# A change to a kernel

A Trainium2 kernel in raw Bass. Each change is traced through the code before it is run; then its result is given, and at the end why.

## The inputs

The reference program's inputs, by name, type and shape:

~~~text
x: float32 [3125, 256]
src: int32 [50000]
dst: int32 [50000]
L0_gnn_weight1: float32 [256, 256]
L1_gnn_eps: float32 []
L1_gnn_W1: float32 [256, 512]
L1_gnn_b1: float32 [512]
L1_gnn_g1: float32 [512]
L1_gnn_beta1: float32 [512]
L1_gnn_W2: float32 [512, 1024]
L1_gnn_b2: float32 [1024]
L1_gnn_g2: float32 [1024]
L1_gnn_beta2: float32 [1024]
L1_gnn_W3: float32 [1024, 512]
L1_gnn_b3: float32 [512]
L1_gnn_g3: float32 [512]
L1_gnn_beta3: float32 [512]
L1_gnn_W4: float32 [512, 256]
L1_gnn_b4: float32 [256]
~~~

## The kernel

This version passes the check below. Parts that the changes do not touch are left out, as marked.

~~~python
import concourse.bass as bass
from concourse import mybir
from contextlib import ExitStack
def gnn_two_layer_program(nc, x, src, dst, W0, eps, W1, b1, g1, be1, W2, b2, g2, be2, W3, b3, g3, be3, W4, b4, out):
    f32, f32r, f16, i32 = mybir.dt.float32, mybir.dt.float32r, mybir.dt.float16, mybir.dt.int32
    ALU, ACT, AX = mybir.AluOpType, mybir.ActivationFunctionType, mybir.AxisListType
    N, D = x.shape
    E = src.shape[0]
    P = 128
    FULL = N // P
    REST = N - FULL * P
    NT = FULL + 1
    CW = 512
    QT = CW // P
    NC = FULL // QT
    TW = 64
    EP = 98
    ET = 4
    ROW = ET * P
    TILES = EP * ET
    EFULL = E // ROW
    ELEFT = E - EFULL * ROW
    WIN = 14
    KEYS = NT * WIN
    AW = 3168
    AW32 = AW // 2
    EDGE_HI = N - 20
    BANKS = 8
    RING = 8
    NWIN = (NC * CW + TW) // WIN
    SLOTS = 4
    UNSPLIT = 2.0 ** -11
    SPLIT = 2.0 ** 11
    LN_EPS = BN_EPS = 1e-5
    FAR = 1.0e6
    H1, H2, H3 = W1.shape[1], W2.shape[1], W3.shape[1]
    DK, K1, K2, K3 = D // P, H1 // P, H2 // P, H3 // P
    STATS = NC + 2
    ctx = ExitStack()
    with ctx:
        def sb(stack, name, shape, dt):
            return stack.enter_context(nc.sbuf_tensor(name, shape, dt))
        def sem(name):
            return ctx.enter_context(nc.semaphore(name))
        ident = sb(ctx, "ident", [P, P], f32)
        ident16 = sb(ctx, "ident16", [P, P], f16)
# ... lines 47 to 49 left out
        epsc = sb(ctx, "epsc", [P, 6], f32)
        w0 = sb(ctx, "w0", [P, DK, D], f32)
        b4row = sb(ctx, "b4row", [P, D], f32)
        bias = {1: sb(ctx, "bias1", [P, K1], f32), 2: sb(ctx, "bias2", [P, K2], f32), 3: sb(ctx, "bias3", [P, K3], f32)}
        gamma = {1: sb(ctx, "gamma1", [P, K1], f32), 2: sb(ctx, "gamma2", [P, K2], f32), 3: sb(ctx, "gamma3", [P, K3], f32)}
        beta = {1: sb(ctx, "beta1t", [P, K1], f32), 2: sb(ctx, "beta2t", [P, K2], f32), 3: sb(ctx, "beta3t", [P, K3], f32)}
        stats = sb(ctx, "stats", [P, K2, STATS, 6], f32)
# ... lines 57 to 60 left out
        ln_st = sb(ctx, "ln_st", [P, NT, 6], f32)
        ln_mv = sb(ctx, "ln_mv", [P, NT, 2], f32)
        ln_tmp = sb(ctx, "ln_tmp", [P, 4, NT], f32)
# ... lines 64 to 67 left out
        counts = sb(graph, "counts", [P, NT, AW], f16)
        feat = sb(graph, "feat", [P, NT, 2 * D], f16)
        build = ExitStack()
# ... lines 71 to 76 left out
        t_key = sb(build, "t_key", [P, TILES], f32)
        t_b = sb(build, "t_b", [P, TILES], f32)
        t_carry = sb(build, "t_carry", [P, TILES], f32)
        t_a16 = sb(build, "t_a16", [P, TILES], f32)
        t_dst = sb(build, "t_dst", [P, TILES], f32)
        base_i = sb(build, "base_i", [1, TILES // 4 + 4, 8], i32)
        build.close()
        conv = ExitStack()
        xt = sb(conv, "xt", [P, QT, D], f32)
        hp = sb(conv, "hp", [P, QT, D], f32)
        hl = sb(conv, "hl", [P, QT, 2 * D], f16)
        u = sb(conv, "u", [P, DK, CW], f32)
        w1 = sb(conv, "w1", [P, DK, H1], f32)
# ... lines 90 to 116 left out
        ps = [ctx.enter_context(nc.psum_tensor(f"ps{i}", [P, CW], f32)) for i in range(8)]
        base_dram = nc.dram_tensor("base_dram", (2, TILES), f32, kind="Internal").ap()
        feat_dram = nc.dram_tensor("feat_dram", (NT * P, 2 * D), f16, kind="Internal").ap()
        x1_dram = nc.dram_tensor("x1_dram", (NT * P, D), f32, kind="Internal").ap()
        tiled = {n: a.rearrange("(t p) d -> p t d", p=P) for n, a in
                 (("feat", feat_dram), ("x1", x1_dram), ("x", x[0:FULL * P, :]), ("out", out[0:FULL * P, :]))}
        c32 = counts[:, :, :].bitcast(f32)
        ci32 = counts[:, :, :].bitcast(i32)
        XC = 1280
        xs = c32[:, :, XC:XC + D]
        O = WIN
        def edges(row):
            return c32[0:EP, row, O:O + ROW]
        def edges_i(row):
            return ci32[0:EP, row, O:O + ROW]
        base_rows = base_i[:, :, :].rearrange("p g t -> p (g t)")
        SRC, DST, AI, BI, AF, BF, DF = range(7)
# ... lines 134 to 138 left out
        def z(k, c, w=CW):
            if w == CW:
                return c32[:, 2 * k:2 * k + 2, bass.ds(c * (CW // 2), CW // 2)]
            return c32[:, 2 * k:2 * k + 2, NC * CW // 2:NC * CW // 2 + TW // 2]
        def two(ap, w):
            return ap.rearrange("p (a b) -> p a b", a=2)
        pads_set, edges_in, pool_ready = sem("pads_set"), sem("edges_in"), sem("pool_ready")
        x_in = [sem(f"x_in{g}") for g in range(5)]
        consts_in, eps_in = sem("consts_in"), sem("eps_in")
        dve_step, act_step, pool_step = sem("dve_step"), sem("act_step"), sem("pool_step")
        nat_ready, lohi_ready, lohi_out, rows_in = sem("nat_ready"), sem("lohi_ready"), sem("lohi_out"), sem("rows_in")
        transposed, tables_ready = sem("transposed"), sem("tables_ready")
        ln_var, ln_sd, ln_norm, ln_relu, feat_ready = sem("ln_var"), sem("ln_sd"), sem("ln_norm"), sem("ln_relu"), sem("feat_ready")
        self_ready = sem("self_ready")
        onehots, counts_done, window_out = sem("onehots"), sem("counts_done"), sem("window_out")
        g_step, g_onehots, g_used, g_window = sem("g_step"), sem("g_onehots"), sem("g_used"), sem("g_window")
        built = sem("built")
        agg = {l: sem(f"agg{l}") for l in (0, 1)}
        u_out = {l: sem(f"u_out{l}") for l in (0, 1)}
        lin = {l: sem(f"lin{l}") for l in (0, 1)}
        x1_done, x_tile_in, l0_step, var0, sd0, norm0 = (sem(n) for n in ("x1_done", "x_tile_in", "l0_step", "var0", "sd0", "norm0"))
        relu0, hi0, lo0, x1b_done, x1_out, feat_out = (sem(n) for n in ("relu0", "hi0", "lo0", "x1b_done", "x1_out", "feat_out"))
        tail_clear = sem("tail_clear")
        feat_in = [sem(f"feat_in{g}") for g in range(5)]
# ... lines 163 to 178 left out
        def wait_apart(eng, semaphore, value):
            eng.wait_ge(semaphore, value)
            eng.sem_inc(waits_apart, 1)
        POOL_SETUP = 10
        KIN = {2: K1, 3: K2, 4: K3}
        MOUT = {2: K2, 3: K3, 4: QT}
        xgroups = [(0, 6), (6, 12), (12, 18), (18, 24), (24, 25)]
        block = ctx.enter_context(nc.Block())
        @block.sync
        def _(sp):
# ... lines 189 to 197 left out
            sp.wait_ge(pool_ready, POOL_SETUP)
            sp.dma_start(base_b[:, 0:TILES], base_dram[0, :].partition_broadcast(P)).then_inc(rows_in, 16)
            sp.dma_start(high_r, base_dram[1:2, :]).then_inc(rows_in, 16)
            sp.sem_inc(x1_out, 16)
            sp.sem_inc(feat_out, 16)
            sp.wait_ge(built, 2)
            sp.dma_start(w1[:, :, :], W1.rearrange("(k p) n -> p k n", p=P)).then_inc(w1_in, 16)
            def load_x(c):
                sp.wait_ge(x1_out, 16 * c + 16)
                sp.dma_start(xt[:, :, :], tiled["x"][:, bass.ds(c * QT, QT), :]).then_inc(x_tile_in, 16)
            def store(c):
                sp.wait_ge(x1b_done, c + 1)
                sp.dma_start(tiled["x1"][:, bass.ds(c * QT, QT), :], xt[:, :, :]).then_inc(x1_out, 16)
                sp.wait_ge(lo0, c + 1)
                sp.dma_start(tiled["feat"][:, bass.ds(c * QT, QT), :], hl[:, :, :]).then_inc(feat_out, 16)
            with sp.Fori(0, NC) as c:
                load_x(c)
                store(c)
            sp.wait_ge(tail_clear, 1)
            sp.dma_start(xt[0:REST, 0, :], x[FULL * P:N, :]).then_inc(x_tile_in, 16)
            sp.wait_ge(x1b_done, NC + 1)
            sp.dma_start(x1_dram[FULL * P:FULL * P + TW, :], xt[0:TW, 0, :]).then_inc(x1_out, 16)
            sp.wait_ge(lo0, NC + 1)
            sp.dma_start(feat_dram[FULL * P:FULL * P + TW, :], hl[0:TW, 0, :]).then_inc(feat_out, 16)
            sp.wait_ge(feat_out, 16 * (NC + 2))
            sp.wait_ge(agg[0], 2 * (NC + 1))
            for g, (a, b) in enumerate(xgroups[:4]):
                sp.dma_start(feat[:, a:b, :], tiled["feat"][:, a:b, :]).then_inc(feat_in[g], 16)
            sp.dma_start(feat[0:TW, FULL, :], feat_dram[FULL * P:FULL * P + TW, :]).then_inc(feat_in[4], 16)
            sp.wait_ge(agg[1], 2 * (NC + 1))
            for k in range(K1):
                sp.dma_start(raw_w[2][:, k, :], W2[k * P:(k + 1) * P, :]).then_inc(w2_in[k], 16)
            sp.dma_start(raw_w[3][:, :, :], W3.rearrange("(k p) n -> p k n", p=P)).then_inc(w3_in, 16)
            sp.dma_start(w4[:, :, :], W4.rearrange("(k p) n -> p k n", p=P)).then_inc(w4_in, 16)
# ... lines 232 to 234 left out
            def x1_load(c, b, lead):
                sp.dma_start(x1t[:, b, :, :], tiled["x1"][:, bass.ds(c * QT, QT), :]).then_inc(x1_in[b], 16)
            sp.wait_ge(bn_ready[2], 1)
            x1_load(0, 0, 0)
            x1_load(1, 1, 0)
            with sp.Fori(0, NC // 2 - 1) as j:
                for b in range(2):
                    c = 2 * j + b
                    sp.wait_ge(o_done, QT * (c + 3))
                    sp.dma_start(tiled["out"][:, bass.ds(c * QT, QT), :], ot[:, b, :, :]).then_inc(o_sent[b], 16)
                    x1_load(c + 2, b, 0)
            for b in range(2):
                c = NC - 2 + b
                sp.wait_ge(o_done, QT * (c + 3))
                sp.dma_start(tiled["out"][:, c * QT:(c + 1) * QT, :], ot[:, b, :, :]).then_inc(o_sent[b], 16)
                if b == 0:
                    sp.dma_start(x1t[0:TW, 0, 0, :], x1_dram[FULL * P:FULL * P + TW, :]).then_inc(x1_in[0], 16)
            sp.wait_ge(o_done, QT * (NC + 2) + 1)
            sp.dma_start(out[FULL * P:N, :], ot[0:REST, 0, 0, :]).then_inc(o_sent[0], 16)
            sp.wait_ge(o_sent[0], 16 * (NC // 2 + 2))
            sp.wait_ge(o_sent[1], 16 * (NC // 2 + 1))
        @block.gpsimd
        def _(pool):
            pool.memset(edges_i(SRC), P * NT).then_inc(pads_set, 1)
            pool.memset(edges_i(DST), N - 1).then_inc(pads_set, 1)
            pool.memset(xs[:, FULL, :], 0.0).then_inc(pool_ready, 1)
            pool.memset(ident[:, :], 0.0).then_inc(pool_ready, 1)
            pool.memset(zero16[:, :], 0.0).then_inc(pool_ready, 1)
            pool.iota(iota_key[:, :], [[1, KEYS]], base=0, channel_multiplier=0, allow_small_or_imprecise_dtypes=True).then_inc(pool_ready, 1)
            pool.iota(iota_b[:, :], [[1, P]], base=0, channel_multiplier=0, allow_small_or_imprecise_dtypes=True).then_inc(pool_ready, 1)
            pool.iota(iota_a[:, :], [[WIN, NT]], base=0, channel_multiplier=0, allow_small_or_imprecise_dtypes=True).then_inc(pool_ready, 1)
            pool.wait_ge(pool_ready, 6)
            pool.affine_select(out=ident[:, :], in_=ident[:, :], compare_op=ALU.not_equal, fill=1.0,
                               base=0, pattern=[[-1, P]], channel_multiplier=1).then_inc(pool_ready, 1)
            pool.wait_ge(pool_ready, 7)
            pool.tensor_copy(ident16[:, :], ident[:, :]).then_inc(pool_ready, 1)
            pool.memset(counts[:, :, 0:WIN], 0.0).then_inc(pool_ready, 1)
            pool.memset(counts[:, :, EDGE_HI:AW], 0.0).then_inc(pool_ready, 1)
            pool.wait_ge(consts_in, 16 * 10)
            def add_b4(c, q, p):
                pool.wait_ge(relu0, c + 1)
                pool.tensor_tensor(xt[0:p, 0:q, :], xt[0:p, 0:q, :], b4row[0:p, :].unsqueeze(1).to_broadcast([p, q, D]),
                                   ALU.add).then_inc(x1b_done, 1)
            with pool.Fori(0, NC) as c:
                add_b4(c, QT, P)
            add_b4(NC, 1, TW)
            pool.wait_ge(w3_in, 16)
            for k in range(K2):
                pool.tensor_copy(hi_w[3][:, k, :], raw_w[3][:, k, :]).then_inc(w_hi[3], 1)
                pool.wait_ge(w_hi[3], k + 1)
                pool.tensor_tensor(lo_w[3][:, k, :], raw_w[3][:, k, :], hi_w[3][:, k, :], ALU.subtract).then_inc(w_lo[3], 1)
        @block.scalar
        def _(act):
            for g, (a, b) in enumerate(xgroups[:4]):
                act.dma_start(xs[:, a:b, :], tiled["x"][:, a:b, :]).then_inc(x_in[g], 16)
            act.wait_ge(pool_ready, 1)
            act.dma_start(xs[0:REST, FULL, :], x[FULL * P:N, :]).then_inc(x_in[4], 16)
            act.dma_start(w0[:, :, :], W0.rearrange("(k p) n -> p k n", p=P)).then_inc(consts_in, 16)
            with nc.allow_non_contiguous_dma(reason="channel vectors, one value per partition"):
                for l, (b_, g_, be_) in {1: (b1, g1, be1), 2: (b2, g2, be2), 3: (b3, g3, be3)}.items():
                    for t, a in ((bias[l], b_), (gamma[l], g_), (beta[l], be_)):
                        act.dma_start(t[:, :], a.rearrange("(k p) -> p k", p=P)).then_inc(consts_in, 16)
                act.dma_start(b4row[:, :], b4.partition_broadcast(P)).then_inc(eps_in, 16)
                act.dma_start(epsc[:, 0:1], eps.partition_broadcast(P)).then_inc(eps_in, 16)
            act.wait_ge(ln_var, 1)
            act.activation(ln_tmp[:, 1, :], ln_tmp[:, 0, :], ACT.Sqrt).then_inc(ln_sd, 1)
            act.wait_ge(ln_norm, 1)
            n = 0
            for g in range(5):
                for s in range(5 * g, 5 * g + 5):
                    n += 1
                    act.activation(xs[:, s, :], xs[:, s, :], ACT.Relu, bias=ln_tmp[:, 3, s:s + 1], scale=ln_tmp[:, 2, s:s + 1]).then_inc(act_step, 1)
                act.wait_ge(act_step, n)
                act.activation(feat[:, 5 * g:5 * g + 5, 0:D], xs[:, 5 * g:5 * g + 5, :], ACT.Copy).then_inc(ln_relu, 1)
            act.sem_inc(window_out, 2 * BANKS)
            act.sem_inc(g_window, 1)
            act.wait_ge(tables_ready, 1)
            slow = act.value_load(flag_i[0:1, 0:1])
            with act.If(slow > 0):
                with act.Fori(0, NWIN) as w:
                    wait_apart(act, g_used, (w + 1) * TILES + RING)
                    act.activation(counts[:, :, bass.ds(w * WIN, WIN)], ps[0][:, 0:KEYS].rearrange("p (a w) -> p a w", w=WIN),
                                   ACT.Copy).then_inc(g_window, 1)
            with act.Else():
                with act.Fori(0, 2 * TILES, 2 * RING) as i:
                    for t0 in range(0, RING, 4):
                        _, firsts = nc.values_load_multi_w_load_instructions(
                            base_rows[0:1, bass.ds(i + 2 * t0, 4)], engines=(mybir.EngineType.Activation,), min_val=0, max_val=N - 1,
                            skip_runtime_bounds_check_because="a dst of the edge list")
                        for t, first in zip(range(t0, t0 + 4), firsts):
                            if t % 2 == 0:
                                wait_apart(act, counts_done, i + 2 * t + 4 + 2 * RING)
                            for n, (a0, a1) in enumerate(((0, NT // 2), (NT // 2, NT))):
                                act.wait_ge(window_out, i + 2 * t + 2 * BANKS - 1 + n)
                                act.activation(counts[:, a0:a1, bass.ds(first, WIN)],
                                               ps[t % BANKS][:, a0 * WIN:a1 * WIN].rearrange("p (a w) -> p a w", w=WIN),
                                               ACT.Copy).then_inc(window_out, 1)
            def sd_relu(c, q, p):
                act.wait_ge(var0, c + 1)
                act.activation(ln_tmp[0:p, 1, 0:q], ln_tmp[0:p, 0, 0:q], ACT.Sqrt).then_inc(sd0, 1)
                act.wait_ge(norm0, c + 1)
                for t in range(q):
                    ins = act.activation(hp[0:p, t, :], xt[0:p, t, :], ACT.Relu, bias=ln_tmp[0:p, 3, t:t + 1], scale=ln_tmp[0:p, 2, t:t + 1])
                ins.then_inc(relu0, 1)
                act.wait_ge(feat_out, 16 * c + 16)
                act.wait_ge(relu0, c + 1)
                act.activation(hl[0:p, 0:q, 0:D], hp[0:p, 0:q, :], ACT.Copy).then_inc(hi0, 1)
            with act.Fori(0, NC) as c:
                sd_relu(c, QT, P)
# ... lines 344 to 346 left out
            def z1_out(c, w):
                for m in range(K1):
                    wait_apart(act, lin[1], K1 * c + m + 1 + K1)
                    act.activation(z(m, c, w), two(ps[m][:, 0:w], w), ACT.Identity, bias=bias[1][:, m:m + 1]).then_inc(z_out[1], 1)
            with act.Fori(0, NC) as c:
                z1_out(c, CW)
            z1_out(NC, TW)
            def bn_root(l, m):
                act.wait_ge(bn_var[l], 1)
                act.activation(bn_tmp[:, 1, 0:m], bn_tmp[:, 0, 0:m], ACT.Sqrt).then_inc(bn_sd[l], 1)
                if l == 1:
                    for k in range(K1):
                        act.wait_ge(w2_in[k], 16)
                        act.activation(hi_w[2][:, k, :], raw_w[2][:, k, :], ACT.Copy).then_inc(w_hi[2], 1)
                act.wait_ge(bn_ready[l], 1)
            def exp_relu(l, c, w):
                for k in range(KIN[l]):
                    wait_apart(act, er_used[l], KIN[l] * c + k + 1)
                    act.activation(two(e_buf[:, k % 2, 0:w], w), z(k, c, w), ACT.Exp, bias=bn_shift[:, k:k + 1], scale=bn_scale[:, k:k + 1])
                    act.activation(two(r_buf[:, k % 2, 0:w], w), z(k, c, w), ACT.Relu, bias=bn_shift[:, k:k + 1], scale=bn_scale[:, k:k + 1]).then_inc(er[l], 1)
            def z_store(l, c, w, ms, bank):
                for m in ms:
                    if m == MOUT[l] - 1:
                        wait_apart(act, act_used[l], KIN[l] * (c + 1) + SLOTS)
                    else:
                        wait_apart(act, prod[l], (MOUT[l] - 1) * c + m + 1)
                    act.activation(z(m, c, w), two(ps[bank + m][:, 0:w], w), ACT.Identity, bias=bias[l][:, m:m + 1]).then_inc(z_out[l], 1)
            HALF = K2 // 2
            bn_root(1, K1)
# ... lines 376 to 402 left out
        def _(dve):
            steps = [0]
            def done(ins):
                steps[0] += 1
                ins.then_inc(dve_step, 1)
                dve.wait_ge(dve_step, steps[0])
            def mark(ins):
                steps[0] += 1
                ins.then_inc(dve_step, 1)
            def sync():
                dve.wait_ge(dve_step, steps[0])
            dve.wait_ge(edges_in, 16 * 6)
# ... lines 415 to 417 left out
            sync()
            dve.tensor_scalar(edges(AF), edges_i(AI), float(WIN), None, ALU.mult).then_inc(nat_ready, 1)
            dve.tensor_copy(edges(BF), edges_i(BI)).then_inc(nat_ready, 1)
            by_tile = edges(DF).rearrange("p (j e) -> p j e", e=P)
            dve.tensor_reduce(lohi[:, 0, :], by_tile, AX.X, ALU.min).then_inc(lohi_ready, 1)
            dve.tensor_reduce(lohi[:, 1, :], by_tile, AX.X, ALU.max).then_inc(lohi_ready, 1)
            for g, (a, b) in enumerate(xgroups):
                dve.wait_ge(x_in[g], 16)
                for s in range(a, b):
                    mark(dve.bn_stats(ln_st[:, s, :], xs[:, s, :]))
            sync()
            for s in range(NT):
                mark(dve.bn_aggr(ln_mv[:, s, :], ln_st[:, s, :]))
            sync()
            dve.tensor_scalar(ln_tmp[:, 0, :], ln_mv[:, :, 1], LN_EPS, None, ALU.add).then_inc(ln_var, 1)
            dve.wait_ge(transposed, 3)
            for bank, t in ((0, t_a16), (1, t_b), (2, t_dst)):
                mark(dve.tensor_copy(t[:, :].rearrange("q (p j) -> q j p", j=ET), ps[bank][:, 0:TILES].rearrange("q (j p) -> q j p", j=ET)))
            dve.wait_ge(ln_sd, 1)
            done(dve.reciprocal(ln_tmp[:, 2, :], ln_tmp[:, 1, :]))
            done(dve.tensor_scalar(ln_tmp[:, 2, :], ln_tmp[:, 2, :], SPLIT, None, ALU.mult))
            dve.scalar_tensor_tensor(ln_tmp[:, 3, :], ln_mv[:, :, 0], -1.0, ln_tmp[:, 2, :], op0=ALU.mult, op1=ALU.mult).then_inc(ln_norm, 1)
            dve.wait_ge(rows_in, 32)
            mark(dve.memset(base_b[:, TILES:TILES + 1], FAR))
            mark(dve.tensor_copy(base_i[:, 0:TILES // 4, 0:4], base_b[0:1, 0:TILES].rearrange("p (g t) -> p g t", t=4)))
            mark(dve.tensor_tensor(rel_t, t_dst[:, :], base_b[:, 0:TILES], ALU.subtract))
            mark(dve.memset(bad, 0.0))
            sync()
# ... lines 446 to 459 left out
            sync()
            done(dve.tensor_scalar(bad[:, 2, 0:TILES - 1], bad[:, 2, 0:TILES - 1], 1.0, None, ALU.is_lt))
            done(dve.tensor_reduce(flag_f[:, :], bad, AX.XY, ALU.add))
            done(dve.tensor_copy(flag_i[:, :], flag_f[:, :]))
            dve.memset(flag_f[:, :], 0.0).then_inc(tables_ready, 1)
            for g in range(5):
                dve.wait_ge(ln_relu, g + 1)
                dve.tensor_tensor(feat[:, 5 * g:5 * g + 5, D:2 * D], xs[:, 5 * g:5 * g + 5, :], feat[:, 5 * g:5 * g + 5, 0:D],
                                  ALU.subtract).then_inc(feat_ready, 1)
            dve.wait_ge(eps_in, 32)
            done(dve.tensor_scalar(epsc[:, 1:2], epsc[:, 0:1], 1.0, None, ALU.add))
            done(dve.tensor_scalar(self_hi[:, :], ident16[:, :], epsc[:, 1:2], None, ALU.mult))
            done(dve.scalar_tensor_tensor(self_lo[:, :], ident16[:, :], epsc[:, 1:2], self_hi[:, :], op0=ALU.mult, op1=ALU.subtract))
            dve.memset(epsc[:, 2:3], 0.0).then_inc(self_ready, 1)
            slow = dve.value_load(flag_i[0:1, 0:1])
            def one_hots(i, half, before, used, ready, carry):
                t0 = 4 * half
                if carry:
                    dve.wait_ge(used, 2 * (i * RING + t0 + 4))
                else:
                    dve.wait_ge(used, before + i * RING + t0 + 4)
                dve.tensor_tensor(oh_b[:, t0:t0 + 4, :], iota_b[:, :].unsqueeze(1).to_broadcast([P, 4, P]),
                                  t_b[:, bass.ds(i * RING + t0, 4)].unsqueeze(2).to_broadcast([P, 4, P]), ALU.is_equal)
                if carry:
                    dve.tensor_tensor(oh_carry[:, t0:t0 + 4, :], iota_a[:, :].unsqueeze(1).to_broadcast([P, 4, NT]),
                                      t_carry[:, bass.ds(i * RING + t0, 4)].unsqueeze(2).to_broadcast([P, 4, NT]), ALU.is_equal)
                for t in range(t0, t0 + 4):
                    dve.tensor_scalar(oh_key[:, t, :], iota_key[:, :], t_key[:, bass.ds(i * RING + t, 1)], None, ALU.is_equal).then_inc(ready, 1)
            with dve.If(slow > 0):
                GS = 6
                with dve.Fori(0, NWIN) as w:
                    dve.wait_ge(g_used, w * TILES + RING)
                    dve.tensor_scalar(t_carry[:, :], t_dst[:, :], 0.0, None, ALU.is_ge).then_inc(g_step, 1)
                    dve.tensor_tensor(t_key[:, :], t_a16[:, :], t_dst[:, :], ALU.add).then_inc(g_step, 1)
                    dve.wait_ge(g_step, w * GS + 2)
                    dve.scalar_tensor_tensor(t_carry[:, :], t_dst[:, :], float(WIN), t_carry[:, :], op0=ALU.is_lt, op1=ALU.mult).then_inc(g_step, 1)
                    dve.wait_ge(g_step, w * GS + 3)
                    dve.scalar_tensor_tensor(t_key[:, :], t_key[:, :], 1.0, t_carry[:, :], op0=ALU.add, op1=ALU.mult).then_inc(g_step, 1)
                    dve.wait_ge(g_step, w * GS + 4)
                    dve.tensor_scalar(t_key[:, :], t_key[:, :], -1.0, None, ALU.add).then_inc(g_step, 1)
                    dve.tensor_scalar(t_dst[:, :], t_dst[:, :], float(-WIN), None, ALU.add).then_inc(g_step, 1)
                    wait_apart(dve, g_step, w * GS + 6)
                    with dve.Fori(0, TILES // RING) as i:
                        for half in range(2):
                            one_hots(i, half, w * TILES, g_used, g_onehots, False)
            with dve.Else():
                with dve.Fori(0, TILES // RING) as i:
                    for half in range(2):
                        one_hots(i, half, 0, counts_done, onehots, True)
            dve.sem_inc(u_out[0], 2)
            dve.sem_inc(u_out[1], 2)
            dve.sem_inc(x1_done, QT)
            dve.sem_inc(stat_done[1], K1)
            def u_half(l, f, c, w):
                dve.wait_ge(lin[l], (QT if l == 0 else K1) * (c + 1))
                dve.wait_ge(agg[l], 2 * c + f + 1)
                dve.tensor_scalar(u[:, f, 0:w], ps[6 + f][:, 0:w], UNSPLIT, None, ALU.mult).then_inc(u_out[l], 1)
            dve.wait_ge(built, 1)
            S0 = 4
            def x1_norm(c, q, p):
                dve.wait_ge(x_tile_in, 16 * c + 16)
                for t in range(q):
                    dve.wait_ge(lin[0], QT * c + t + 1 + QT)
                    dve.scalar_tensor_tensor(xt[0:p, t, :], ps[t][0:p, 0:D], 0.0, xt[0:p, t, :], op0=ALU.max, op1=ALU.add).then_inc(x1_done, 1)
                dve.wait_ge(x1_done, QT * c + q + QT)
                for t in range(q):
                    ins = dve.bn_stats(ln_st[0:p, t, :], xt[0:p, t, :])
                ins.then_inc(l0_step, 1)
                wait_apart(dve, l0_step, S0 * c + 1)
                for t in range(q):
                    ins = dve.bn_aggr(ln_mv[0:p, t, :], ln_st[0:p, t, :])
                ins.then_inc(l0_step, 1)
                dve.wait_ge(l0_step, S0 * c + 2)
                dve.tensor_scalar(ln_tmp[0:p, 0, 0:q], ln_mv[0:p, 0:q, 1], LN_EPS, None, ALU.add).then_inc(var0, 1)
                dve.wait_ge(sd0, c + 1)
                dve.reciprocal(ln_tmp[0:p, 2, 0:q], ln_tmp[0:p, 1, 0:q]).then_inc(l0_step, 1)
                dve.wait_ge(l0_step, S0 * c + 3)
                dve.tensor_scalar(ln_tmp[0:p, 2, 0:q], ln_tmp[0:p, 2, 0:q], SPLIT, None, ALU.mult).then_inc(l0_step, 1)
                dve.wait_ge(l0_step, S0 * c + 4)
                dve.scalar_tensor_tensor(ln_tmp[0:p, 3, 0:q], ln_mv[0:p, 0:q, 0], -1.0, ln_tmp[0:p, 2, 0:q], op0=ALU.mult, op1=ALU.mult).then_inc(norm0, 1)
                dve.wait_ge(hi0, c + 1)
                dve.tensor_tensor(hl[0:p, 0:q, D:2 * D], hp[0:p, 0:q, :], hl[0:p, 0:q, 0:D], ALU.subtract).then_inc(lo0, 1)
            u_half(0, 0, 0, CW)
            u_half(0, 1, 0, CW)
# ... lines 544 to 553 left out
            def z_stats(l, c, w, ms, credit):
                for m in ms:
                    dve.wait_ge(z_out[l], credit + len_m[l] * c + m + 1)
                    if w == CW:
                        dve.bn_stats(stats[:, m, bass.ds(c, 1), :], z(m, c, w)).then_inc(stat_done[l], 1)
                    else:
                        tail = z(m, c, w)
                        dve.bn_stats(stats[:, m, NC, :], tail[:, 0, 0:TW // 2])
                        dve.bn_stats(stats[:, m, NC + 1, :], tail[:, 1, 0:REST - TW // 2]).then_inc(stat_done[l], 1)
            len_m = {1: K1, 2: K2, 3: K3}
            def bn_finish(l, m, credit):
                dve.wait_ge(stat_done[l], credit + m * (NC + 1))
                for t in range(m):
                    mark(dve.bn_aggr(bn_mv[:, t, :], stats[:, t, :, :].rearrange("p c s -> p (c s)")))
                sync()
                dve.tensor_scalar(bn_tmp[:, 0, 0:m], bn_mv[:, 0:m, 1], BN_EPS, None, ALU.add).then_inc(bn_var[l], 1)
                dve.wait_ge(bn_sd[l], 1)
                done(dve.reciprocal(bn_tmp[:, 2, 0:m], bn_tmp[:, 1, 0:m]))
                done(dve.tensor_tensor(bn_scale[:, 0:m], bn_tmp[:, 2, 0:m], gamma[l][:, 0:m], ALU.mult))
                done(dve.tensor_tensor(bn_tmp[:, 3, 0:m], bn_mv[:, 0:m, 0], bn_scale[:, 0:m], ALU.mult))
                dve.tensor_tensor(bn_shift[:, 0:m], beta[l][:, 0:m], bn_tmp[:, 3, 0:m], ALU.subtract).then_inc(bn_ready[l], 1)
            u_half(1, 0, 0, CW)
            u_half(1, 1, 0, CW)
# ... lines 577 to 586 left out
            def elu(l, c, w, split_weights=False):
                K = KIN[l]
                ring = K3 if l == 4 else SLOTS
                for k in range(K):
                    if split_weights:
                        dve.wait_ge(w_hi[2], k + 1)
                        dve.tensor_tensor(lo_w[2][:, k, :], raw_w[2][:, k, :], hi_w[2][:, k, :], ALU.subtract).then_inc(w_lo[2], 1)
                    dve.wait_ge(er[l], K * c + k + 1)
                    dve.scalar_tensor_tensor(t_buf[:, k % 2, 0:w], e_buf[:, k % 2, 0:w], 1.0, r_buf[:, k % 2, 0:w],
                                             op0=ALU.min, op1=ALU.add).then_inc(er_used[l], 1)
                    dve.wait_ge(act_used[l], K * c + k + 1)
                    dve.wait_ge(er_used[l], K * c + k + 1 + 2)
                    if l == 4:
                        dve.tensor_scalar(act_in[:, k, 0:w], t_buf[:, k % 2, 0:w], -1.0, None, ALU.add).then_inc(act_ready[l], 1)
                    else:
                        hi = act_hi[:, k % ring, 0:w]
                        dve.tensor_scalar(hi, t_buf[:, k % 2, 0:w], -1.0, None, ALU.add).then_inc(hi_ready[l], 1)
                        dve.wait_ge(hi_ready[l], K * c + k + 1)
                        dve.scalar_tensor_tensor(act_lo[:, k % ring, 0:w], t_buf[:, k % 2, 0:w], -1.0, hi,
                                                 op0=ALU.add, op1=ALU.subtract).then_inc(act_ready[l], 1)
            for l in (2, 3, 4):
                dve.sem_inc(er_used[l], 2)
            dve.sem_inc(o_done, 2 * QT)
            HALF = K2 // 2
# ... lines 611 to 628 left out
            def add_x1(c, b, n, p, q):
                dve.wait_ge(x1_in[b], 16 * n + 16)
                dve.wait_ge(o_sent[b], 16 * n + 16)
                for t in range(q):
                    if t == QT - 1:
                        dve.wait_ge(act_used[4], K3 * (c + 2))
                    elif q == 1:
                        dve.wait_ge(act_used[4], K3 * (c + 2))
                    else:
                        dve.wait_ge(prod[4], (QT - 1) * c + t + 1)
                    dve.tensor_tensor(ot[0:p, b, t, :], ps[4 * b + t][0:p, 0:D], x1t[0:p, b, t, :], ALU.add).then_inc(o_done, 1)
            elu(4, 0, CW)
            with dve.Fori(0, NC // 2 - 1) as j:
# ... lines 642 to 650 left out
        def _(pe):
# ... lines 652 to 662 left out
            def open_bank(bank):
                pe.matmul(ps[bank][:, 0:KEYS], zero16[:, :], iota_key[:, :], start=True, stop=False, skip_group_check=True)
            with pe.If(slow > 0):
                with pe.Fori(0, NWIN) as w:
                    pe.wait_ge(g_window, w + 1)
                    open_bank(0)
                    with pe.Fori(0, TILES // RING) as i:
                        for t in range(RING):
                            pe.wait_ge(g_onehots, w * TILES + i * RING + t + 1)
                            pe.matmul(ps[0][:, 0:KEYS], oh_b[:, t, :], oh_key[:, t, :], start=False, stop=True,
                                      skip_group_check=True).then_inc(g_used, 1)
                pe.wait_ge(g_window, NWIN + 1)
            with pe.Else():
                open_bank(0)
                with pe.Fori(0, TILES // RING) as i:
                    for t in range(RING):
                        if t % 2 == 0:
                            pe.wait_ge(onehots, i * RING + t + 2)
                            pe.wait_ge(window_out, 2 * (i * RING + t) + 6)
                        pe.matmul(ps[t % BANKS][:, 0:KEYS], oh_b[:, t, :], oh_key[:, t, :], start=False, stop=True,
# ... lines 683 to 717 left out
            def linear0(c, w):
                pe.wait_ge(u_out[0], 2 * c + 4)
                for q in range(max(1, w // P)):
                    p = min(P, w)
                    pe.wait_ge(x1_done, QT * c + q + 1)
                    for k in range(DK):
                        ins = pe.matmul(ps[q][0:p, 0:D], u[:, k, q * P:q * P + p], w0[:, k, :], start=(k == 0), stop=(k == DK - 1))
                    ins.then_inc(lin[0], 1)
            def linear1(c, w):
                pe.wait_ge(u_out[1], 2 * c + 4)
                for m in range(K1):
                    pe.wait_ge(z_out[1], K1 * c + m + 1)
                    for k in range(DK):
                        ins = pe.matmul(ps[m][:, 0:w], w1[:, k, m * P:(m + 1) * P], u[:, k, 0:w], start=(k == 0), stop=(k == DK - 1))
                    ins.then_inc(lin[1], 1)
# ... lines 733 to 750 left out
            def dense_chunk(l, c, w, ms, bank, first=False):
                K, M = KIN[l], MOUT[l]
# ... lines 753 to 767 left out
            def out_chunk(c, w, b, n):
                K = K3
# ... lines 770 to 801 left out
_INS = ['x', 'src', 'dst', 'L0_gnn_weight1', 'L1_gnn_eps', 'L1_gnn_W1', 'L1_gnn_b1', 'L1_gnn_g1', 'L1_gnn_beta1',
        'L1_gnn_W2', 'L1_gnn_b2', 'L1_gnn_g2', 'L1_gnn_beta2', 'L1_gnn_W3', 'L1_gnn_b3', 'L1_gnn_g3', 'L1_gnn_beta3',
        'L1_gnn_W4', 'L1_gnn_b4']
def kernel(**inputs):
# ... lines 806 to 811 left out
    for name in _INS:
        a = _np.ascontiguousarray(inputs[name])
        arrays[f"in_{name}_dram"] = a
        args.append(nc.dram_tensor(f"in_{name}_dram", a.shape, _mybir.dt.from_np(a.dtype), kind="ExternalInput").ap())
    args.append(nc.dram_tensor("out_0_dram", inputs["x"].shape, _mybir.dt.float32, kind="ExternalOutput").ap())
# ... lines 817 to 820 left out
~~~

## The check

Each version is built for the chip and then run in the instruction-level simulator with its race detector on. The run must end, and the outputs must be finite and agree with the reference within bounds. A version can fail by a data race, a semaphore race, a deadlock, NaN or inf, wrong values, a read of memory that it has not written, or a refusal by the build. The simulator fills memory that was never written with NaN and refuses most reads of bytes that still belong to an earlier tile.

## Change 1, to the kernel above

~~~diff
--- before.py
+++ after.py
@@ -27,6 +27,8 @@
     EDGE_HI = N - 20
     BANKS = 8
     RING = 8
+    LN_STEP = 8
+    X_READ = 20
     NWIN = (NC * CW + TW) // WIN
     SLOTS = 4
     UNSPLIT = 2.0 ** -11
@@ -80,6 +82,7 @@
         t_a16 = sb(build, "t_a16", [P, TILES], f32)
         t_dst = sb(build, "t_dst", [P, TILES], f32)
         base_i = sb(build, "base_i", [1, TILES // 4 + 4, 8], i32)
+        diag = sb(build, "diag", [P, P], f32)
         build.close()
         conv = ExitStack()
         xt = sb(conv, "xt", [P, QT, D], f32)
@@ -124,6 +127,7 @@
         ci32 = counts[:, :, :].bitcast(i32)
         XC = 1280
         xs = c32[:, :, XC:XC + D]
+        assert (X_READ * RING + 1) * WIN + WIN <= 2 * XC
         O = WIN
         def edges(row):
             return c32[0:EP, row, O:O + ROW]
@@ -148,7 +152,8 @@
         dve_step, act_step, pool_step = sem("dve_step"), sem("act_step"), sem("pool_step")
         nat_ready, lohi_ready, lohi_out, rows_in = sem("nat_ready"), sem("lohi_ready"), sem("lohi_out"), sem("rows_in")
         transposed, tables_ready = sem("transposed"), sem("tables_ready")
-        ln_var, ln_sd, ln_norm, ln_relu, feat_ready = sem("ln_var"), sem("ln_sd"), sem("ln_norm"), sem("ln_relu"), sem("feat_ready")
+        ln_stat, ln_aggr, ln_inv, ln_y, ln_hi, self_step = (sem(n) for n in ("ln_stat", "ln_aggr", "ln_inv", "ln_y", "ln_hi", "self_step"))
+        ln_var, ln_sd, ln_norm, feat_ready = sem("ln_var"), sem("ln_sd"), sem("ln_norm"), sem("feat_ready")
         self_ready = sem("self_ready")
         onehots, counts_done, window_out = sem("onehots"), sem("counts_done"), sem("window_out")
         g_step, g_onehots, g_used, g_window = sem("g_step"), sem("g_onehots"), sem("g_used"), sem("g_window")
@@ -201,6 +206,7 @@
             sp.sem_inc(x1_out, 16)
             sp.sem_inc(feat_out, 16)
             sp.wait_ge(built, 2)
+            sp.wait_ge(self_ready, 1)
             sp.dma_start(w1[:, :, :], W1.rearrange("(k p) n -> p k n", p=P)).then_inc(w1_in, 16)
             def load_x(c):
                 sp.wait_ge(x1_out, 16 * c + 16)
@@ -215,14 +221,15 @@
                 store(c)
             sp.wait_ge(tail_clear, 1)
             sp.dma_start(xt[0:REST, 0, :], x[FULL * P:N, :]).then_inc(x_tile_in, 16)
+            sp.wait_ge(agg[0], 2 * (NC + 1))
+            sp.wait_ge(feat_out, 16 * (NC + 1))
+            for g, (a, b) in enumerate(xgroups[:4]):
+                sp.dma_start(feat[:, a:b, :], tiled["feat"][:, a:b, :]).then_inc(feat_in[g], 16)
             sp.wait_ge(x1b_done, NC + 1)
             sp.dma_start(x1_dram[FULL * P:FULL * P + TW, :], xt[0:TW, 0, :]).then_inc(x1_out, 16)
             sp.wait_ge(lo0, NC + 1)
             sp.dma_start(feat_dram[FULL * P:FULL * P + TW, :], hl[0:TW, 0, :]).then_inc(feat_out, 16)
             sp.wait_ge(feat_out, 16 * (NC + 2))
-            sp.wait_ge(agg[0], 2 * (NC + 1))
-            for g, (a, b) in enumerate(xgroups[:4]):
-                sp.dma_start(feat[:, a:b, :], tiled["feat"][:, a:b, :]).then_inc(feat_in[g], 16)
             sp.dma_start(feat[0:TW, FULL, :], feat_dram[FULL * P:FULL * P + TW, :]).then_inc(feat_in[4], 16)
             sp.wait_ge(agg[1], 2 * (NC + 1))
             for k in range(K1):
@@ -270,6 +277,25 @@
             pool.tensor_copy(ident16[:, :], ident[:, :]).then_inc(pool_ready, 1)
             pool.memset(counts[:, :, 0:WIN], 0.0).then_inc(pool_ready, 1)
             pool.memset(counts[:, :, EDGE_HI:AW], 0.0).then_inc(pool_ready, 1)
+            pool.wait_ge(eps_in, 32)
+            pool.tensor_scalar(epsc[:, 1:2], epsc[:, 0:1], 1.0, None, ALU.add).then_inc(self_step, 1)
+            pool.wait_ge(self_step, 1)
+            pool.tensor_scalar(diag[:, :], ident[:, :], epsc[:, 1:2], None, ALU.mult).then_inc(self_step, 1)
+            pool.wait_ge(self_step, 2)
+            pool.tensor_copy(self_hi[:, :], diag[:, :]).then_inc(self_step, 1)
+            pool.wait_ge(self_step, 3)
+            pool.tensor_tensor(self_lo[:, :], diag[:, :], self_hi[:, :], ALU.subtract).then_inc(self_ready, 1)
+            pool.wait_ge(ln_norm, 1)
+            for s in range(NT):
+                pool.tensor_scalar(xs[:, s, :], xs[:, s, :], ln_tmp[:, 2, s:s + 1], ln_tmp[:, 3, s:s + 1], ALU.mult, ALU.add).then_inc(ln_y, 1)
+            for g in range(5):
+                five = slice(5 * g, 5 * g + 5)
+                pool.wait_ge(ln_y, 5 * g + 5)
+                pool.tensor_scalar(xs[:, five, :], xs[:, five, :], 0.0, None, ALU.max).then_inc(ln_hi, 1)
+                pool.wait_ge(ln_hi, 2 * g + 1)
+                pool.tensor_copy(feat[:, five, 0:D], xs[:, five, :]).then_inc(ln_hi, 1)
+                pool.wait_ge(ln_hi, 2 * g + 2)
+                pool.tensor_tensor(feat[:, five, D:2 * D], xs[:, five, :], feat[:, five, 0:D], ALU.subtract).then_inc(feat_ready, 1)
             pool.wait_ge(consts_in, 16 * 10)
             def add_b4(c, q, p):
                 pool.wait_ge(relu0, c + 1)
@@ -296,39 +322,37 @@
                         act.dma_start(t[:, :], a.rearrange("(k p) -> p k", p=P)).then_inc(consts_in, 16)
                 act.dma_start(b4row[:, :], b4.partition_broadcast(P)).then_inc(eps_in, 16)
                 act.dma_start(epsc[:, 0:1], eps.partition_broadcast(P)).then_inc(eps_in, 16)
-            act.wait_ge(ln_var, 1)
-            act.activation(ln_tmp[:, 1, :], ln_tmp[:, 0, :], ACT.Sqrt).then_inc(ln_sd, 1)
-            act.wait_ge(ln_norm, 1)
-            n = 0
-            for g in range(5):
-                for s in range(5 * g, 5 * g + 5):
-                    n += 1
-                    act.activation(xs[:, s, :], xs[:, s, :], ACT.Relu, bias=ln_tmp[:, 3, s:s + 1], scale=ln_tmp[:, 2, s:s + 1]).then_inc(act_step, 1)
-                act.wait_ge(act_step, n)
-                act.activation(feat[:, 5 * g:5 * g + 5, 0:D], xs[:, 5 * g:5 * g + 5, :], ACT.Copy).then_inc(ln_relu, 1)
+            def ln_root():
+                act.wait_ge(ln_var, 1)
+                act.activation(ln_tmp[:, 1, :], ln_tmp[:, 0, :], ACT.Sqrt).then_inc(ln_sd, 1)
             act.sem_inc(window_out, 2 * BANKS)
             act.sem_inc(g_window, 1)
             act.wait_ge(tables_ready, 1)
             slow = act.value_load(flag_i[0:1, 0:1])
             with act.If(slow > 0):
+                ln_root()
                 with act.Fori(0, NWIN) as w:
                     wait_apart(act, g_used, (w + 1) * TILES + RING)
                     act.activation(counts[:, :, bass.ds(w * WIN, WIN)], ps[0][:, 0:KEYS].rearrange("p (a w) -> p a w", w=WIN),
                                    ACT.Copy).then_inc(g_window, 1)
             with act.Else():
-                with act.Fori(0, 2 * TILES, 2 * RING) as i:
-                    for t0 in range(0, RING, 4):
-                        _, firsts = nc.values_load_multi_w_load_instructions(
-                            base_rows[0:1, bass.ds(i + 2 * t0, 4)], engines=(mybir.EngineType.Activation,), min_val=0, max_val=N - 1,
-                            skip_runtime_bounds_check_because="a dst of the edge list")
-                        for t, first in zip(range(t0, t0 + 4), firsts):
-                            if t % 2 == 0:
-                                wait_apart(act, counts_done, i + 2 * t + 4 + 2 * RING)
-                            for n, (a0, a1) in enumerate(((0, NT // 2), (NT // 2, NT))):
-                                act.wait_ge(window_out, i + 2 * t + 2 * BANKS - 1 + n)
-                                act.activation(counts[:, a0:a1, bass.ds(first, WIN)],
-                                               ps[t % BANKS][:, a0 * WIN:a1 * WIN].rearrange("p (a w) -> p a w", w=WIN),
-                                               ACT.Copy).then_inc(window_out, 1)
+                def copy_loop(start, end):
+                    with act.Fori(2 * RING * start, 2 * RING * end, 2 * RING) as i:
+                        for t0 in range(0, RING, 4):
+                            _, firsts = nc.values_load_multi_w_load_instructions(
+                                base_rows[0:1, bass.ds(i + 2 * t0, 4)], engines=(mybir.EngineType.Activation,), min_val=0, max_val=N - 1,
+                                skip_runtime_bounds_check_because="a dst of the edge list")
+                            for t, first in zip(range(t0, t0 + 4), firsts):
+                                if t % 2 == 0:
+                                    wait_apart(act, counts_done, i + 2 * t + 4 + 2 * RING)
+                                for n, (a0, a1) in enumerate(((0, NT // 2), (NT // 2, NT))):
+                                    act.wait_ge(window_out, i + 2 * t + 2 * BANKS - 1 + n)
+                                    act.activation(counts[:, a0:a1, bass.ds(first, WIN)],
+                                                   ps[t % BANKS][:, a0 * WIN:a1 * WIN].rearrange("p (a w) -> p a w", w=WIN),
+                                                   ACT.Copy).then_inc(window_out, 1)
+                copy_loop(0, LN_STEP)
+                ln_root()
+                copy_loop(LN_STEP, TILES // RING)
             def sd_relu(c, q, p):
                 act.wait_ge(var0, c + 1)
                 act.activation(ln_tmp[0:p, 1, 0:q], ln_tmp[0:p, 0, 0:q], ACT.Sqrt).then_inc(sd0, 1)
@@ -421,22 +445,10 @@
             by_tile = edges(DF).rearrange("p (j e) -> p j e", e=P)
             dve.tensor_reduce(lohi[:, 0, :], by_tile, AX.X, ALU.min).then_inc(lohi_ready, 1)
             dve.tensor_reduce(lohi[:, 1, :], by_tile, AX.X, ALU.max).then_inc(lohi_ready, 1)
-            for g, (a, b) in enumerate(xgroups):
-                dve.wait_ge(x_in[g], 16)
-                for s in range(a, b):
-                    mark(dve.bn_stats(ln_st[:, s, :], xs[:, s, :]))
-            sync()
-            for s in range(NT):
-                mark(dve.bn_aggr(ln_mv[:, s, :], ln_st[:, s, :]))
-            sync()
-            dve.tensor_scalar(ln_tmp[:, 0, :], ln_mv[:, :, 1], LN_EPS, None, ALU.add).then_inc(ln_var, 1)
             dve.wait_ge(transposed, 3)
             for bank, t in ((0, t_a16), (1, t_b), (2, t_dst)):
                 mark(dve.tensor_copy(t[:, :].rearrange("q (p j) -> q j p", j=ET), ps[bank][:, 0:TILES].rearrange("q (j p) -> q j p", j=ET)))
-            dve.wait_ge(ln_sd, 1)
-            done(dve.reciprocal(ln_tmp[:, 2, :], ln_tmp[:, 1, :]))
-            done(dve.tensor_scalar(ln_tmp[:, 2, :], ln_tmp[:, 2, :], SPLIT, None, ALU.mult))
-            dve.scalar_tensor_tensor(ln_tmp[:, 3, :], ln_mv[:, :, 0], -1.0, ln_tmp[:, 2, :], op0=ALU.mult, op1=ALU.mult).then_inc(ln_norm, 1)
+            sync()
             dve.wait_ge(rows_in, 32)
             mark(dve.memset(base_b[:, TILES:TILES + 1], FAR))
             mark(dve.tensor_copy(base_i[:, 0:TILES // 4, 0:4], base_b[0:1, 0:TILES].rearrange("p (g t) -> p g t", t=4)))
@@ -463,14 +475,20 @@
             done(dve.tensor_copy(flag_i[:, :], flag_f[:, :]))
             dve.memset(flag_f[:, :], 0.0).then_inc(tables_ready, 1)
             for g in range(5):
-                dve.wait_ge(ln_relu, g + 1)
-                dve.tensor_tensor(feat[:, 5 * g:5 * g + 5, D:2 * D], xs[:, 5 * g:5 * g + 5, :], feat[:, 5 * g:5 * g + 5, 0:D],
-                                  ALU.subtract).then_inc(feat_ready, 1)
-            dve.wait_ge(eps_in, 32)
-            done(dve.tensor_scalar(epsc[:, 1:2], epsc[:, 0:1], 1.0, None, ALU.add))
-            done(dve.tensor_scalar(self_hi[:, :], ident16[:, :], epsc[:, 1:2], None, ALU.mult))
-            done(dve.scalar_tensor_tensor(self_lo[:, :], ident16[:, :], epsc[:, 1:2], self_hi[:, :], op0=ALU.mult, op1=ALU.subtract))
-            dve.memset(epsc[:, 2:3], 0.0).then_inc(self_ready, 1)
+                dve.wait_ge(x_in[g], 16)
+            def ln_variance():
+                dve.wait_ge(ln_stat, NT)
+                for s in range(NT):
+                    dve.bn_aggr(ln_mv[:, s, :], ln_st[:, s, :]).then_inc(ln_aggr, 1)
+                dve.wait_ge(ln_aggr, NT)
+                dve.tensor_scalar(ln_tmp[:, 0, :], ln_mv[:, :, 1], LN_EPS, None, ALU.add).then_inc(ln_var, 1)
+            def ln_scale_shift():
+                dve.wait_ge(ln_sd, 1)
+                dve.reciprocal(ln_tmp[:, 2, :], ln_tmp[:, 1, :]).then_inc(ln_inv, 1)
+                dve.wait_ge(ln_inv, 1)
+                dve.tensor_scalar(ln_tmp[:, 2, :], ln_tmp[:, 2, :], SPLIT, None, ALU.mult).then_inc(ln_inv, 1)
+                dve.wait_ge(ln_inv, 2)
+                dve.scalar_tensor_tensor(ln_tmp[:, 3, :], ln_mv[:, :, 0], -1.0, ln_tmp[:, 2, :], op0=ALU.mult, op1=ALU.mult).then_inc(ln_norm, 1)
             slow = dve.value_load(flag_i[0:1, 0:1])
             def one_hots(i, half, before, used, ready, carry):
                 t0 = 4 * half
@@ -486,6 +504,11 @@
                 for t in range(t0, t0 + 4):
                     dve.tensor_scalar(oh_key[:, t, :], iota_key[:, :], t_key[:, bass.ds(i * RING + t, 1)], None, ALU.is_equal).then_inc(ready, 1)
             with dve.If(slow > 0):
+                for s in range(NT):
+                    dve.bn_stats(ln_st[:, s, :], xs[:, s, :]).then_inc(ln_stat, 1)
+                ln_variance()
+                ln_scale_shift()
+                dve.wait_ge(feat_ready, 5)
                 GS = 6
                 with dve.Fori(0, NWIN) as w:
                     dve.wait_ge(g_used, w * TILES + RING)
@@ -503,9 +526,21 @@
                         for half in range(2):
                             one_hots(i, half, w * TILES, g_used, g_onehots, False)
             with dve.Else():
-                with dve.Fori(0, TILES // RING) as i:
-                    for half in range(2):
-                        one_hots(i, half, 0, counts_done, onehots, True)
+                def one_hot_loop(start, end, stats=0):
+                    with dve.Fori(start, end) as i:
+                        for half in range(2):
+                            one_hots(i, half, 0, counts_done, onehots, True)
+                        for n in range(stats):
+                            s = bass.ds(stats * i + n, 1)
+                            dve.bn_stats(ln_st[:, s, :], xs[:, s, :]).then_inc(ln_stat, 1)
+                one_hot_loop(0, LN_STEP, stats=NT // LN_STEP)
+                dve.bn_stats(ln_st[:, FULL, :], xs[:, FULL, :]).then_inc(ln_stat, 1)
+                ln_variance()
+                one_hot_loop(LN_STEP, LN_STEP + 2)
+                ln_scale_shift()
+                one_hot_loop(LN_STEP + 2, X_READ)
+                dve.wait_ge(feat_ready, 5)
+                one_hot_loop(X_READ, TILES // RING)
             dve.sem_inc(u_out[0], 2)
             dve.sem_inc(u_out[1], 2)
             dve.sem_inc(x1_done, QT)
@@ -515,6 +550,7 @@
                 dve.wait_ge(agg[l], 2 * c + f + 1)
                 dve.tensor_scalar(u[:, f, 0:w], ps[6 + f][:, 0:w], UNSPLIT, None, ALU.mult).then_inc(u_out[l], 1)
             dve.wait_ge(built, 1)
+            dve.wait_ge(self_ready, 1)
             S0 = 4
             def x1_norm(c, q, p):
                 dve.wait_ge(x_tile_in, 16 * c + 16)
~~~

### Trace

**1. Hunks in order.**
- Constants `LN_STEP = 8`, `X_READ = 20`.
- New build tensor `diag` [P,P] f32, and an assert on window columns against `XC`.
- Semaphores: `ln_stat, ln_aggr, ln_inv, ln_y, ln_hi, self_step` added, `ln_relu` removed.
- SP: waits `self_ready` before the `w1` load; the four `feat` reloads move ahead of the tail stores.
- Pool: takes over `self_hi`/`self_lo`, normalisation, relu and the hi/lo split into `feat`.
- ACT: normalisation leaves; the copy loop is cut at step 8 with `ln_root()` between the parts, and the slow branch calls it first.
- DVE: early LayerNorm leaves; `x_in` waits move; `bn_stats` goes into the one-hot loop, which is cut into 8, 2, 10 and the rest; a wait on `feat_ready` 5 stands at step 20; a `self_ready` wait stands after `built`.

**2. Statistics coverage.** With 25 tiles (`ln_st` has NT rows, groups end at 25), `NT // LN_STEP` is 3. Trip i=0 takes s=0,1,2; i=4 takes 12,13,14; i=7 takes 21,22,23. The separate line takes `FULL`=24. `ln_stat` reaches 25 and `ln_variance` waits for `NT`. The operand `xs[:, bass.ds(s,1), :]` is [P,1,D] into [P,1,6]. The slow branch also adds 25. Every tile is written before `bn_aggr` reads it.

**3. Who fills xs before these reads?** The DVE waits `x_in[g]` 16 for all five groups ahead of the branch, so both branches are covered. Rows past `REST` of tile 24 come from the Pool memset, ordered by `act.wait_ge(pool_ready, 1)` before the tail DMA, whose `x_in[4]` the DVE waits on.

**4. Same-engine hazards on DVE.** The Trainium skill's VectorE page says the drain does not make a same-engine read-after-write safe. `ln_aggr` ≥ 25 guards the variance add, `ln_inv` 1 and 2 guard the scale and the shift. The t_* copies are now followed by `sync()`, replacing the waits that the removed `done` calls supplied before `rel_t` reads `t_dst`. `flag_i` is under `done` before `value_load`. All closed.

**5. Can the split loops deadlock?** ACT's first loop covers `i` = 0..112 step 16, tiles 0..63. Its last pair, tile 62, needs `counts_done` ≥ 112+12+4+16 = 144. That form implies a credit of 16 and two counts a tile, 64 tiles done; the producing line is not printed. PE asks `onehots` ≥ 64 for tile 62, and the DVE has issued exactly 64 in `one_hot_loop(0, 8)`. So ACT reaches `ln_root` without anything later from the DVE.
- `ln_variance` waits only on DVE's own counts, so `ln_var` arrives.
- Trips 8 and 9 need up to 2*(72+4)=152, or 68 tiles by that credit: (152-16)/2 = 68. Those matmuls need `window_out` 2*66+6=138 for pair 66, that is 61 copied tiles after ACT's credit of 16. ACT has already copied 64 before `ln_root`.
- `ln_sd` needs only `ln_var`. The second ACT loop runs 128..784, which is tiles 64..391.

No cycle is in the printed lines.

**6. The wait at X_READ.** `dve.wait_ge(feat_ready, 5)` needs Pool, which needs `ln_norm` (issued after trip 9) and `eps_in` 32 (two DMAs, both issued by ACT early). Pool waits on nothing after tile 160 before giving `feat_ready`. The slow branch has `ln_variance`, `ln_scale_shift`, then the same wait, while ACT runs `ln_root()` first. Both close. Whether PE waits on `feat_ready` or `self_ready` before the counts loop lies partly in lines left out; nothing printed does so.

**7. Do count windows overwrite xs while it is live?** This is the riskiest overlap. xs occupies f16 columns from 2*1280 = 2560 in every tile row. Before the wait, at most tiles 0..159 have one-hots. The assert gives (161)*14+14 = 2268 ≤ 2560, assuming bases advance by at most one window. The check for that (`bad`, `flag_i`) is partly left out; with 392 tiles over roughly 3100 nodes, sorted destinations advance about 8 a tile, so tile 159 starts near 1280, far below. Tile 160 and later depend on the chain `feat_ready` → DVE → `onehots` → PE → `counts_done` → ACT. In the slow branch every copy follows that wait too. The byte ranges are disjoint within each tile row, and concurrent strided accesses to `counts` already exist (the first-window memset beside the xs DMAs).

**8. Edge rows.** ACT now starts copying sooner relative to LayerNorm. Edges sit in f16 columns from 28 to 28+1024 and their readers feed `transposed` and `rows_in`, both waited before `tables_ready`, which ACT still awaits. Closed.

**9. Pool instructions.** All operands are SBUF, so the PSUM ban does not apply. `tensor_scalar` takes f32 [P,1] scalars. The Trainium skill's GPSIMD page warns that consecutive Pool instructions are no barrier between cores; here each dependent one waits: `ln_y` 5g+5 (5, 15, 25 for g=0, 2, 4), `ln_hi` 2g+1 and 2g+2, `self_step` 1, 2, 3. The in-place write of xs follows `ln_norm`, hence every `bn_stats` read. The arithmetic relu(x*scale+shift) is unchanged apart from rounding. `feat_ready` still totals 5 and `self_ready` 1. `pool_ready` still totals 10.

**10. Lifetime of `diag`.** It lies in the build stack, whose bytes the conv tensors reuse. Its last reader is the `self_lo` subtract that raises `self_ready`. SP waits `self_ready` before `w1` and `xt` loads; the DVE waits it before `u`. ACT's `hp`/`hl` follow `var0`, Pool's `xt` is its own later work after `relu0`. Closed. It adds 512 bytes a partition; the total cannot be formed from the printed allocations.

**11. Reuse of `ln_tmp`, `ln_mv`, `ln_st`.** `x1_norm` rewrites them after `feat_ready` 5, when Pool has finished reading. Closed by that wait.

**12. SP reorder.** The reload waits `agg[0]` ≥ 2*(NC+1), so PE is done with the old features, and `feat_out` ≥ 16*(NC+1): credit 16 plus NC stores, all landed. Stores are serialised because ACT's `hl` write waits `feat_out` 16*c+16. Only full tiles are reloaded; tile 24 still waits 16*(NC+2). Could the earlier `agg[0]` wait block the tail? The tail x DMA is already issued; ACT's tail needs `feat_out` 16*NC+16, already met; aggregation of the tail needs neither tail store on any printed line (aggregate is partly left out).

**13. Removed names.** `ln_relu` has no printed use left. `act_step` loses its increments and its printed wait together. `epsc[:, 2:3]` carried only the increment, now on `self_lo`.

**14. Weighing.** No fault is found. The riskiest access is ACT's window copy into `counts` while DVE and Pool still use xs, closed by `dve.wait_ge(feat_ready, 5)` before step 20 and the 2268 ≤ 2560 assert. Remaining doubt is in unseen PE waits, the hidden base check and space. The forecast is a pass.

Verdict before the run: it passes the check (chance of passing: 84 in 100).

### Result

The version passed the check.

## Why change 1 passed

A near version failed with a data race:

~~~text
RaceCondition: Single-core race (core 0)
READ(t_dst) without proper synchronization with prior op WRITE(t_dst) which is DVE instruction #10, but this READ is only synchronized with DVE instructions through #7.
Prior Instruction I-1574 : DVE TensorCopy out=[dt.float32@t_dst_set:[[392, 128], [1, 4], [4, 98]]] in=[dt.float32@ps2_set:[[512, 128], [1, 392]]]  update:S[dve_step]++1
Current Instruction I-1578 : DVE TensorTensor out=[dt.float32@counts_set+23774:[[39600, 128], [1, 392]]] in=[dt.float32@t_dst_set:[[392, 128], [1, 392]], dt.float32@counts_set+22190:[[39600, 128], [1, 392]]] op=AluOpType.subtract  update:S[dve_step]++1
~~~

From that version to this one:

~~~diff
--- before.py
+++ after.py
@@ -449,4 +449,5 @@
             for bank, t in ((0, t_a16), (1, t_b), (2, t_dst)):
                 mark(dve.tensor_copy(t[:, :].rearrange("q (p j) -> q j p", j=ET), ps[bank][:, 0:TILES].rearrange("q (j p) -> q j p", j=ET)))
+            sync()
             dve.wait_ge(rows_in, 32)
             mark(dve.memset(base_b[:, TILES:TILES + 1], FAR))
~~~

The change could most easily break where the early LayerNorm is removed from the DVE stream. In the original, `done(dve.reciprocal(ln_tmp[:, 2, :], ...))` stood after the three marked copies into `t_a16`, `t_b` and `t_dst`. Its wait on `dve_step` covered those copies as well as the reciprocal. With that block moved, the added `sync()` takes over, ahead of `tensor_tensor(rel_t, t_dst[:, :], ...)`.

The near version lacks only that line. Its message names the pair: the TensorCopy into `t_dst` (DVE instruction #10) and the subtract that reads it, synchronised only through #7. `rows_in` orders DMA data, not that copy.

The rule comes from the message, and the Trainium skill's VectorE page agrees: program order on DVE does not make a read-after-write safe without a semaphore. That page also measured that one intervening DVE op removes staleness. A memset and the `base_i` copy intervene here, so harm on a chip is unclear (not run).

The new cross-engine work is held by `dve.wait_ge(feat_ready, 5)` before `one_hot_loop(X_READ, ...)`, with windows below it bounded by 2268 against 2560 if bases advance by at most one window a tile, a check that is partly left out.

The trace in hindsight. The forecast was right. Step 4 decided it: it names `sync()` as the replacement for the removed `done` waits, exactly the line the near version lacks.

Step 5 is false: "Trips 8 and 9 need up to 2*(72+4)=152, or 68 tiles". Trip 9's second half needs 2*(72+4+4)=160, or 72 tiles. The pair at tile 70 then needs `window_out` 146, or 65 copied tiles, so 64 before `ln_root` do not suffice. The loop still advances because `ln_variance()` precedes trip 8, which lets ACT pass `ln_root` and copy on.

Steps 5, 6, 7 and 12 leaned on left-out lines; step 7's base estimate was a guess. The pass settles the space doubt and the unseen PE waits for the branch that ran.

To carry over. When a block is moved off an engine's stream, list every earlier write that its waits also covered, and check that a wait still stands before the next read of each, on the same engine too.
